# A change to a kernel

A Trainium2 kernel in raw Bass. Each change is traced through the code before it is run; then its result is given, and at the end why.

## The inputs

From the reference program:

~~~python
kernel_name = 'mk_xattn_ffn_d1_seqx_r4_08d96b'
~~~

The reference program's inputs, by name, type and shape:

~~~text
x: float32 [16, 256, 256]
ctx_1024: float32 [16, 256, 256]
L0_xattn_w_q: float32 [256, 256]
L0_xattn_w_k: float32 [256, 256]
L0_xattn_w_v: float32 [256, 256]
L0_xattn_w_o: float32 [256, 256]
L0_ffn_q_node_w: float32 [15, 256]
L0_ffn_q_node_b: float32 [15]
L0_ffn_q_w1: float32 [16, 256, 64]
L0_ffn_q_b1: float32 [16, 64]
L0_ffn_q_w2: float32 [16, 64, 256]
L0_ffn_q_b2: float32 [16, 256]
L0_ffn_k_node_w: float32 [15, 256]
L0_ffn_k_node_b: float32 [15]
L0_ffn_k_w1: float32 [16, 256, 64]
L0_ffn_k_b1: float32 [16, 64]
L0_ffn_k_w2: float32 [16, 64, 256]
L0_ffn_k_b2: float32 [16, 256]
L0_ffn_v_node_w: float32 [15, 256]
L0_ffn_v_node_b: float32 [15]
L0_ffn_v_w1: float32 [16, 256, 64]
L0_ffn_v_b1: float32 [16, 64]
L0_ffn_v_w2: float32 [16, 64, 256]
L0_ffn_v_b2: float32 [16, 256]
~~~

## The kernel

This version passes the check below. Parts that the changes do not touch are left out, as marked.

~~~python
from contextlib import ExitStack
import concourse.bass as bass
import numpy as np
from concourse import mybir
FP, BF, FR, I32 = mybir.dt.float32, mybir.dt.bfloat16, mybir.dt.float32r, mybir.dt.int32
ALU, ACT, AX = mybir.AluOpType, mybir.ActivationFunctionType, mybir.AxisListType
P = 128
NB, S, D = 16, 256, 256
T = S // P
C = D // P
NH = 16
DK = D // NH
HQ = 32 // DK
PARTS = 4
KS = PARTS * DK
TREES, LEAVES, NODES, HID = 3, 16, 15, 64
TL = TREES * LEAVES
RUN = P
NTOK = NB * S
BLOCKS = (NTOK - LEAVES) // RUN + LEAVES
BLOCKS += -BLOCKS % 8
ROWS = BLOCKS * RUN
EPS = 1e-5
WIDE = 3
Q_FACTOR = (2.0 ** 126, 2.0 ** 80, 2.0 ** 34), (2.0 ** -12, 2.0 ** -58, 2.0 ** -104)
K_FACTOR = (-2.0 ** -103, -2.0 ** -57, -2.0 ** -11), (-2.0 ** 35, -2.0 ** 81, -2.0 ** 127)
KN = KS + (P + WIDE - 1) // WIDE
KM = KN + 2
SC = DK ** -0.5
SC2 = D ** -0.5
PAIRS = NH // 2
STACKS = 3
UNLOADS = 16 * 4
LAG = 3
RING = 3
SLOTS = 0, 1, 2, 4, 5, 6
NAL = 25
NPLACE = 20
PIECES = 4
FIRST = 8
U = 4
UP = 8
KB = 9
KFIRST = 5
GATHER_FROM = 14
XB = 8
QB = XB // 2
AHEAD = 2
TABLE2 = 3, 7
PAIRB = BLOCKS // 2
QUADB = BLOCKS // 4
W2, B1 = C * HID, C * HID + D
WROW = B1 + 1
def build(nc, x, ctxT, wqT, wkT, wvT, woT, nodeT, nodeb, leafw1, leafw2, out):
    ctx = ExitStack()
    scope = ExitStack()
    with ctx:
        def sb(name, shape, dt=FP, at=ctx):
            return at.enter_context(nc.sbuf_tensor(name, shape, dt))
        def sem(name):
            return ctx.enter_context(nc.semaphore(name))
        def sems(name, n=2):
            return [sem(f"{name}{i}") for i in range(n)]
        xs_dram = [nc.dram_tensor(f"xs_dram{t}", [ROWS, D], FP, kind="Internal").ap() for t in range(TREES)]
        parts_dram = [nc.dram_tensor(f"parts_dram{i}", [2, C, 2, P, S], FP, kind="Internal").ap() for i in range(2)]
        ys_dram = [nc.dram_tensor(f"ys_dram{t}", [ROWS, D], FP, kind="Internal").ap() for t in range(TREES)]
        x1_dram = nc.dram_tensor("x1_dram", [NTOK, D], FP, kind="Internal").ap()
# ... lines 68 to 84 left out
        pgno = sb("pgno", [P, 1])
        rk, over, jump, base, row, own = (sb(n, [P, T, TL]) for n in ("rk", "over", "jump", "base", "row", "own"))
        placef, place48 = sb("placef", [P, T * TREES]), sb("place48", [P, T * TREES])
        place_i, page_i = sb("place_i", [P, T * TREES], I32), sb("page_i", [P, T * TREES], I32)
        leafcol = sb("leafcol", [P, TREES])
        leafdiag = sb("leafdiag", [P, TREES, BLOCKS], BF)
        blockleaf = sb("blockleaf", [P, TREES * BLOCKS], I32)
        pairs = [ctx.enter_context(nc.psum_tensor(f"banks{i}", [P, 2, 512], FP)) for i in range(4)]
        banks = [pairs[i // 2][:, i % 2, :] for i in range(8)]
        def at(name, shape, dt=FP):
            return sb(name, shape, dt, scope)
        wq, wk = (at(n, [P, C, D]) for n in ("wq", "wk"))
        xt = [at(f"xt{i}", [P, T, D]) for i in range(2)]
        ct = [at(f"ct{i}", [P, C, S]) for i in range(2)]
        xn = [at(f"xn{i}", [P, T, D]) for i in range(2)]
        xnT = at("xnT", [P, C * S])
        q_hi, q_lo, k_hi, k_lo = ([at(f"{n}{i}", [P, C, S], FR) for i in range(2)]
                                  for n in ("q_hi", "q_lo", "k_hi", "k_lo"))
        q4, k4 = [], []
        for i in range(2):
            q4.append(at(f"q4{i}", [P, NH, S], FR))
            k4.append(at(f"k4{i}", [P, NH, S], FR))
        wv, wo = (at(n, [P, C, D]) for n in ("wv", "wo"))
        ndT = at("ndT", [P, C, TREES * NODES])
        ndb = at("ndb", [P, T, TREES * NODES])
        xr = [at(f"xr{i}", [P, T, D]) for i in range(2)]
        vp = [at(f"vp{i}", [P, T, NH, 32]) for i in range(2)]
        pt = at("pt", [P, NH, 384])
        mneg = [at(f"mneg{i}", [P, T, NH]) for i in range(2)]
        m_hi, m_lo = at("m_hi", [P, S], FR), at("m_lo", [P, S], FR)
        kf, qf = m_hi[KS:P, :].bitcast(FP), m_lo[KS:P, :].bitcast(FP)
        nd = [at(f"nd{i}", [P, C * S]) for i in range(HQ)]
        rden = [at(f"rden{i}", [P, T * C * 4]) for i in range(HQ)]
        arow = at("arow", [P, T, D])
        aT = at("aT", [P, C * S])
        x1 = [at(f"x1{i}", [P, T, D]) for i in range(2)]
        xn2T = at("xn2T", [P, C * S])
        st1, st2 = at("st1", [P, T, 6]), at("st2", [P, T, 6])
        mv1, mv2 = at("mv1", [P, T, 2]), at("mv2", [P, T, 2])
        ve1, ve2, rs1, rs2 = (at(n, [P, T]) for n in ("ve1", "ve2", "rs1", "rs2"))
        mhalf = at("mhalf", [P, T])
        sc = at("sc", [P, T, TREES * NODES])
        g2 = at("g2", [P, T * TREES, NODES, 2])
        l2, l3 = at("l2", [P, T * TREES, 4]), at("l3", [P, T * TREES, 8])
        oh = [at(f"oh{i}", [P, T * TREES * LEAVES], BF) for i in range(2)]
        xn2s = [at(f"xn2s{i}", [P, T, D]) for i in range(RING)]
        b2raw, zero = at("b2raw", [P, TREES, D]), at("zero", [P, 3 * D])
        scope.close()
        tables = sb("tables", [P, 2 * LEAVES * WROW])
        wl = [wl0[:]] + [tables[:, t * LEAVES * WROW:(t + 1) * LEAVES * WROW].rearrange("p (l n) -> p l n", l=LEAVES)
                         for t in range(2)]
        wb1 = [sb(f"wb1{i}", [P, 2, W2]) for i in range(UP)]
        wb2 = [sb(f"wb2{i}", [P, WROW - W2]) for i in range(UP)]
        xb = [sb(f"xb{i}", [P, 4, D]) for i in range(QB)]
        xbT = [sb(f"xbT{i}", [P, C, 4, P]) for i in range(2)]
        hT = [sb(f"hT{i}", [P, 2, P]) for i in range(2)]
        yb = [sb(f"yb{i}", [P, 4, D]) for i in range(QB)]
        q_all, k_all = (sb(n, [P, NB, T * D]) for n in ("q_all", "k_all"))
        carved = [0]
        def carve(n, *shape):
            first = carved[0]
            carved[0] += n
            assert carved[0] <= 2 * LEAVES * WROW
            part = tables[:, first:first + n]
            return part.rearrange("p (t d) -> p t d", t=shape[0]) if shape else part
        vr = [carve(T * D, T) for _ in range(U)]
        qT, kT = ([carve(C * S) for _ in range(2)] for _ in "qk")
        pr = [carve(T * S, T) for _ in range(2)]
        prT = [carve(T * S, T) for _ in range(2)]
        m2, mb2, sum2, rsum2 = ([carve(T) for _ in range(2)] for _ in range(4))
        x1r = [carve(T * D, T) for _ in range(U)]
        res = [carve(T * D, T) for _ in range(U)]
        consts, weights, vp_ones = sem("consts"), sem("weights"), sem("vp_ones")
        ident_ok, ones_ok, wq_in, wk_in = (sem(n) for n in "ident_ok ones_ok wq_in wk_in".split())
        wt_late = sems("wt_late", TREES)
        x_in, c_in, xr_in = sems("x_in"), sems("c_in"), sems("xr_in")
        zeroed_first, zeroed = sem("zeroed_first"), sems("zeroed")
        (stats1, aggr1, var1, rstd1, xn_done, xnT_ps, xnT_sb, q_ps, qh_sb, ql_sb, k_ps, kh_sb, kl_sb,
         v_ps, v_sb, s_ps, max_sb, mT_ps, mh_sb, ml_sb, st_ps, exp_sb, pv_ps, nd_sb, ndT_ps, rden_sb, a_sb, aT_ps, aT_sb,
         wo_ps, x1_sb, stats2, aggr2, var2, rstd2, xn2_sb, xn2T_ps, xn2T_sb, node_ps, sc_sb,
         g_step, lvl2, lvl3, oh_sb, rank_ps, alloc, alloc_const) = (
            sem(n) for n in
            ("stats1 aggr1 var1 rstd1 xn_done xnT_ps xnT_sb q_ps qh_sb ql_sb k_ps kh_sb kl_sb "
             "v_ps v_sb s_ps max_sb mT_ps mh_sb ml_sb st_ps exp_sb pv_ps nd_sb ndT_ps rden_sb a_sb aT_ps aT_sb "
             "wo_ps x1_sb stats2 aggr2 var2 rstd2 xn2_sb xn2T_ps xn2T_sb node_ps sc_sb "
             "g_step lvl2 lvl3 oh_sb rank_ps alloc alloc_const").split())
        stacked = [sems(f"stacked_r{r}_") for r in range(4)]
        unloaded = sems("unloaded")
        passed = sem("passed")
        m_row, k_factor, q_factor = sem("m_row"), sem("k_factor"), sem("q_factor")
        k_rows, q_rows = sems("k_rows"), sems("q_rows")
        x1_out = sems("x1_out")
        owned_sb, leafcol_sb, leafdiag_sb, leaf_ps, leaves = (
            sem(n) for n in "owned_sb leafcol_sb leafdiag_sb leaf_ps leaves".split())
        scat = [sems(f"scat{t}_", RING) for t in range(TREES)]
        (xbT_ps, xbT_sb, h_ps, h_sb, y_ps, y_sb, w_cp, b2_zero, b2_in, b2_hi, b2_lo, b2_sb, pmod_sb, sel_sb2) = (
            sem(n) for n in ("xbT_ps xbT_sb h_ps h_sb y_ps y_sb w_cp b2_zero b2_in b2_hi b2_lo b2_sb pmod_sb "
                             "sel_sb2").split())
        xb_in, y_out = sems("xb_in", QB), sems("y_out", QB)
        xb_first = sem("xb_first")
        q_in, k_in, k_late = sem("q_in"), sem("k_in"), sems("k_late", (NB - KFIRST + 1) // 2)
# ... lines 186 to 190 left out
        def ge(eng, semaphore, value):
            if not isinstance(value, int) or value > 0:
                eng.wait_ge(semaphore, value)
        def apart(eng):
            eng.sem_inc(passed)
        def pipeline(step):
            for b in range(NB + 3):
                step(b, b // 2, b % 2)
        def zero_from(b):
            return 3 * (b + 2) if b <= 4 else 18 + 2 * (b - 4)
        def by_page(ap):
            return ap.rearrange("(s g) d -> s g d", g=BLOCKS)
        def al(m, k):
            return NAL * m + k
        def scattered(eng, tree, m):
            eng.wait_ge(scat[tree][m % RING], 16 * T * (m // RING + 1))
        def lag(b):
            return LAG + 1 if b < NB - 1 else LAG
        def st_banks(b, p):
            return S_BANKS if PAIRS * b + p >= PAIRS * (NB - 2) + 5 and p % 2 == 1 else ST_BANKS
        def has(b, k):
            return 0 <= b + k < NB
        def upto(b, k):
            return min(b + k + 1, NB)
        def ge_edge(eng, semaphore, b, k):
            ge(eng, semaphore, upto(b, k))
        NCONST = 3
        WARM, FILL, FILL_K, FILL_X = 36, 6, 24, 8
        IDLE = 14, 24, 30, 8, 16, 70, 12
        NALC = 11
        S_BANKS, ST_BANKS, W_BANKS, G6, G7 = pairs[0], pairs[1], banks[4:6], banks[6], banks[7]
        block = ctx.enter_context(nc.Block())
        @block.sync
        def _(sp):
            def load_x(b, s):
                ge(sp, xn_done, T * (b - 1))
                sp.dma_start(xt[s][:], x[bass.ds(b * S, S), :].rearrange("(t p) d -> p t d", p=P)).then_inc(x_in[s], 16)
            def load_c(b, s):
                ge(sp, v_ps, b - 1)
                sp.dma_start(ct[s][:], ctxT[bass.ds(b * D, D), :].rearrange("(c p) k -> p c k", p=P)).then_inc(c_in[s], 16)
            def load_xr(b, s):
                ge(sp, x1_sb, b - 1)
                sp.dma_start(xr[s][:], x[bass.ds(b * S, S), :].rearrange("(t p) d -> p t d", p=P)).then_inc(xr_in[s], 16)
            def landed(n):
                return 16 * STACKS * n
            def unload(b, n, s, m):
                hi, lo, hi_sem, lo_sem = ((q_hi, q_lo, qh_sb, ql_sb), (k_hi, k_lo, kh_sb, kl_sb))[m]
                if m == 0:
                    for r in range(4):
                        ge(sp, stacked[r][s], landed(n))
                sp.wait_ge(hi_sem, b + 1)
                sp.wait_ge(lo_sem, b + 1)
                for r, part in enumerate((hi, lo)):
                    sp.dma_start(parts_dram[s][m, :, r].rearrange("c p k -> p c k"), part[s][:].bitcast(FP)).then_inc(unloaded[s], 16)
            def stack(b, s, r, ms=(0, 1)):
                ge(sp, st_ps, PAIRS * (b - 2) + 2 * r + 2)
                c, par = r // HQ, r % HQ
                hs = slice(4 * r, 4 * r + 4)
                for m, full in enumerate((q4, k4)):
                    if m in ms and m == 0:
                        src = parts_dram[s][m, c].rearrange("r (d e n) k -> e (r d) (n k)", e=HQ, n=4)[par]
                        sp.dma_start(full[s][0:KS, hs, :].bitcast(FP).rearrange("p h k -> p (h k)"),
                                     src.unsqueeze(1).to_broadcast([2 * DK, 2, 4 * S])).then_inc(stacked[r][s], 16)
                    if m in ms and m == 1:
                        src = parts_dram[s][m, c].rearrange("r (d e n) k -> e d r (n k)", e=HQ, n=4)[par]
                        for x in range(2):
                            sp.dma_start(full[s][2 * DK * x:2 * DK * (x + 1), hs, :].bitcast(FP).rearrange("p h k -> p (h k)"),
                                         src).then_inc(stacked[r][s], 16)
            def zero_pages(b):
                k = 3 if b <= 3 else 2
                done = zeroed_first if b <= 3 else zeroed[b % 2]
                for tree in range(TREES):
                    sp.dma_start(by_page(xs_dram[tree])[:, zero_from(b):zero_from(b + 1), :],
                                 zero[:, 0:k * D].rearrange("p (r d) -> p r d", d=D)).then_inc(done, 16)
            def zero_after(b):
                sp.wait_ge(zeroed[b % 2], 16 * TREES * ((b - 4) // 2))
                zero_pages(b)
            def load_table(t, k):
                ls = slice(k * LEAVES // PIECES, (k + 1) * LEAVES // PIECES)
                sp.dma_start(wl[t][:, ls, 0:W2], leafw1[t, :, ls, :]).then_inc(wt_late[t], 16)
                for half in (0, HID):
                    sp.dma_start(wl[t][half:half + HID, ls, W2:WROW], leafw2[t, 0:HID, ls, :]).then_inc(wt_late[t], 16)
            def first_weights(k):
                ls = slice(k * LEAVES // FIRST, (k + 1) * LEAVES // FIRST)
                sp.dma_start(wl0[:, ls, 0:W2], leafw1[0, :, ls, :]).then_inc(wt_late[0], 16)
                for half in (0, HID):
                    sp.dma_start(wl0[half:half + HID, ls, W2:WROW], leafw2[0, 0:HID, ls, :]).then_inc(wt_late[0], 16)
                if k == 0:
                    sp.wait_ge(b2_zero, 1)
                    for row in range(0, P, 32):
                        sp.dma_start(b2raw[row:row + LEAVES, :, :],
                                     leafw2[:, HID, :, 0:D].rearrange("t l d -> l t d")).then_inc(b2_in, 16)
            def step(b, n, u):
                if b == NB - 1:
                    sp.wait_ge(ml_sb, b + 1)
                    sp.wait_ge(st_ps, PAIRS * (b - 1))
                    sp.dma_start(q4[u][KN + 1:KM, :, :].bitcast(FP), m_lo[0:NH, :].bitcast(FP)).then_inc(m_row, 16)
                if has(b, 3):
                    load_x(b + 3, 1 - u)
                if has(b, 1):
                    stack(b + 1, 1 - u, 2)
                if has(b, 1):
                    stack(b + 1, 1 - u, 3)
                if has(b, 2):
                    unload(b + 2, n + 1, u, 0)
                if b <= NB:
                    zero_pages(b)
                if b == NB + 1:
                    zero_after(b + 1)
                if has(b, -1):
                    load_xr(b - 1, 1 - u)
                if has(b, -2):
                    ge(sp, x1_sb, b - 1)
                    sp.dma_start(x1_dram[bass.ds((b - 2) * S, S), :].rearrange("(t p) d -> p t d", p=P),
                                 x1[u][:]).then_inc(x1_out[u], 16)
                if has(b, 2):
                    sp.wait_ge(unloaded[u], UNLOADS * (n + 1) + 16 * 2)
                    unload(b + 2, n + 1, u, 1)
                    stack(b + 2, u, 0, ms=(0,))
                    sp.wait_ge(unloaded[u], UNLOADS * (n + 2))
                    stack(b + 2, u, 0, ms=(1,))
                if has(b, 3):
                    load_c(b + 3, 1 - u)
# ... lines 314 to 357 left out
            def quad_rows(ap, q):
                return by_page(ap)[:, 4 * q:4 * q + 4, :]
            def load_quad(q):
                if q % QUADB == 0:
                    for m in range(NB - RING, NB):
                        scattered(sp, q // QUADB, m)
                ge(sp, xbT_ps, q - QB + 1)
                rows = quad_rows(xs_dram[q // QUADB], q % QUADB)
                if q == 0:
                    sp.dma_start(xb[0][:, 0:2, :], rows[:, 0:2, :]).then_inc(xb_first, 16)
                    sp.dma_start(xb[0][:, 2:4, :], rows[:, 2:4, :]).then_inc(xb_in[0], 16)
                else:
                    sp.dma_start(xb[q % QB][:], rows).then_inc(xb_in[q % QB], 16)
            def store_quad(q):
                sp.wait_ge(y_sb, q + 1)
                sp.dma_start(quad_rows(ys_dram[q // QUADB], q % QUADB), yb[q % QB][:]).then_inc(y_out[q % QB], 16)
# ... lines 374 to 385 left out
            def rows(ap, b):
                return ap[bass.ds(b * S, S), :].rearrange("(t p) d -> p t d", p=P)
            def load_x1r(i, u):
                b = i * U + u
                ge(sp, res_sb, T * (b - U + 1))
                sp.dma_start(x1r[u][:], rows(x1_dram, b)).then_inc(x1r_in[u], 16)
            def store_final(i, u):
                b = i * U + u
                sp.wait_ge(res_sb, T * (b + 1))
                sp.dma_start(rows(out, b), res[u][:]).then_inc(r_out[u], 16)
# ... lines 396 to 409 left out
        def _(pe):
            mm = nc.tensor.matmul
            def project(ps, w, actT):
                for o in range(C):
                    for c in range(C):
                        last = mm(ps[:, o * S:o * S + S], w[:, c, o * P:o * P + P], actT(c),
                                  start=(c == 0), stop=(c == C - 1))
                return last
            def scores(b, n, u, j):
                if j % 2 == 0:
                    pe.wait_ge(stacked[j // 2][1 - u], 16 * STACKS * (n + 1 + u))
                if j == 0 and b == 0:
                    pe.wait_ge(k_rows[1], 1)
                    pe.wait_ge(q_rows[1], 1)
                ge(pe, max_sb, PAIRS * (b + 1) + j)
                for e in range(2):
                    t, ps, q, k = 2 * j + e, S_BANKS[:, e, :], q4[1 - u], k4[1 - u]
                    mm(ps[:, 0:S], q[0:KN, t, P:S], k[0:KN, t, :], start=True, stop=True)
                    last = mm(ps[:, S:S + P], q[0:KN, t, 0:P], k[0:KN, t, 0:P], start=True, stop=True)
                last.then_inc(s_ps, 1)
            def scores_T(b, u, p):
                if p == 0:
                    pe.wait_ge(m_row, 32 * (b + 1))
                turn = PAIRS * b + p
                ge(pe, exp_sb, turn if turn < PAIRS * (NB - 2) + 5 else turn - 1)
                for e in range(2):
                    t, ps, q, k = 2 * p + e, st_banks(b, p)[:, e, :], q4[u], k4[u]
                    mm(ps[:, 0:S], k[0:KM, t, 0:P], q[0:KM, t, :], start=True, stop=True)
                    last = mm(ps[:, S:S + P], k[0:KM, t, P:S], q[0:KM, t, P:S], start=True, stop=True)
                last.then_inc(st_ps, 1)
# ... lines 440 to 454 left out
            def rows_of(b, par):
                pe.wait_ge(nd_sb, HQ * (b - 1) + par + 1)
                for t in range(T):
                    for c in range(C):
                        last = nc.tensor.transpose(W_BANKS[par][:, (t * C + c) * P:(t * C + c) * P + P],
                                                   nd[par][:, c * S + t * P:c * S + t * P + P], ident[:])
                last.then_inc(ndT_ps, 1)
            def rank(b, u):
                pe.wait_ge(oh_sb, b - 2)
                ge(pe, ml_sb, upto(b, 0))
                o = oh[1 - u]
                mm(G6[:, 128:128 + TL], trib[:], o[:, 0:TL], start=True, stop=True)
                mm(G6[:, 192:192 + TL], trib[:], o[:, TL:2 * TL], start=True, stop=False)
                mm(G6[:, 192:192 + TL], onesb[:], o[:, 0:TL], start=False, stop=True)
                mm(G6[:, 256:256 + TL], onesb[:], o[:, 0:TL], start=True, stop=False)
                mm(G6[:, 256:256 + TL], onesb[:], o[:, TL:2 * TL], start=False, stop=True
                   ).then_inc(rank_ps, 1)
            def maxima_T(b, u):
                pe.wait_ge(max_sb, PAIRS * (b + 1))
                ge(pe, xnT_sb, upto(b, 2))
                ge_edge(pe, sc_sb, b, -3)
                for t in range(T):
                    last = nc.tensor.transpose(G6[0:NH, t * P:t * P + P], mneg[u][:, t, :], ident[:])
                last.then_inc(mT_ps, 1)
            def warm(n):
                for _ in range(n):
                    mm(S_BANKS[:, 0, 0:P], onesb[:], onesb[:], start=True, stop=True)
            def step(b, n, u):
                for j in range(PAIRS):
# ... lines 484 to 517 left out
                    if j == 3 and has(b, 2):
                        pe.wait_ge(c_in[u], 16 * (n + 2))
                        pe.wait_ge(qh_sb, b + 3)
                        pe.wait_ge(ql_sb, b + 3)
# ... lines 522 to 543 left out
                    if j == 5 and has(b, 1):
                        pe.wait_ge(c_in[1 - u], 16 * (n + 1 + u))
                        pe.wait_ge(kh_sb, upto(b, 2))
                        pe.wait_ge(kl_sb, upto(b, 2))
# ... lines 548 to 605 left out
            def transpose_in(b):
                pe.wait_ge(xn_done, T * (b + 1))
                ge(pe, xnT_sb, b)
                for t in range(T):
                    for c in range(C):
                        last = nc.tensor.transpose(G6[:, c * S + t * P:c * S + t * P + P],
                                                   xn[b % 2][:, t, c * P:c * P + P], ident[:])
                last.then_inc(xnT_ps, 1)
            def ramp():
                pe.wait_ge(ones_ok, 1)
                warm(WARM)
                pe.wait_ge(c_in[0], 16)
                pe.wait_ge(wk_in, 16)
                project(W_BANKS[0], wk, lambda c: ct[0][:, c, :]).then_inc(k_ps, 1)
# ... lines 620 to 625 left out
                project(G7, wq, lambda c: xnT[:, c * S:c * S + S]).then_inc(q_ps, 1)
                pe.wait_ge(c_in[1], 16)
                project(W_BANKS[1], wk, lambda c: ct[1][:, c, :]).then_inc(k_ps, 1)
                transpose_in(1)
# ... lines 630 to 650 left out
            pe.wait_ge(leafdiag_sb, TREES)
            pe.wait_ge(x1_sb, NB)
            mm(G7[:, 0:TREES * BLOCKS], onesb[:], leafdiag[:].rearrange("p r b -> p (r b)"),
               start=True, stop=True).then_inc(leaf_ps, 1)
            warm(IDLE[6])
            Q = TREES * QUADB
# ... lines 657 to 669 left out
            def block_h(q):
                pe.wait_ge(xbT_sb, q + 1)
                pe.wait_ge(w_cp, 8 * (q + 1))
                ge(pe, y_sb, 2 * (q // 2) - 1)
                for r in range(2):
                    for c in range(C):
                        for e in range(2):
                            last = mm(banks[4 + q % 2][e * HID:(e + 1) * HID, r * P:r * P + P],
                                      wb1[(2 * q + r) % UP][:, e, c * HID:c * HID + HID], xbT[q % 2][:, c, 2 * e + r, :],
                                      start=(c == 0), stop=(c == C - 1))
                last.then_inc(h_ps, 1)
# ... lines 681 to 710 left out
            def transposes(i, u):
# ... lines 712 to 717 left out
                for ps, src, done, free in ((banks[0], q_all, tq_ps, qT_sb), (banks[1], k_all, tk_ps, kT_sb)):
                    ge(pe, free, b)
                    for t in range(T):
                        for c in range(C):
                            last = nc.tensor.transpose(ps[:, c * S + t * P:c * S + t * P + P],
                                                       src[:, b, t * D + c * P:t * D + c * P + P], ident[:])
                    last.then_inc(done, 1)
            def scores(i, u):
                b, w = i * U + u, u % 2
                pe.wait_ge(qT_sb, b + 1)
                pe.wait_ge(kT_sb, b + 1)
                ge(pe, e2_sb, T * (b - 1))
                for t in range(T):
                    for c in range(C):
                        last = mm(banks[2 + w][:, t * S:t * S + S], qT[w][:, c * S + t * P:c * S + t * P + P],
                                  kT[w][:, c * S:c * S + S], start=(c == 0), stop=(c == C - 1))
                last.then_inc(s2_ps, 1)
            def probs_T(i, u):
                b, w = i * U + u, u % 2
                pe.wait_ge(e2_sb, T * (b + 1))
                ge(pe, pT_sb, b - 1)
                for qt in range(T):
                    for kt in range(T):
                        last = nc.tensor.transpose(banks[4 + w][:, kt * S + qt * P:kt * S + qt * P + P],
                                                   pr[w][:, qt, kt * P:kt * P + P], ident[:])
                last.then_inc(pT_ps, 1)
            def values(i, u):
                b, w = i * U + u, u % 2
                pe.wait_ge(pT_sb, b + 1)
                pe.wait_ge(v_in[u], 32 * (i + 1))
                ge(pe, res_sb, T * (b - 1))
                for t in range(T):
                    for kt in range(T):
                        last = mm(banks[6 + w][:, t * D:t * D + D], prT[w][:, kt, t * P:t * P + P], vr[u][:, kt, :],
                                  start=(kt == 0), stop=(kt == T - 1))
                last.then_inc(o_ps, 1)
            def finals(i, more):
                for u in range(U):
                    if u + 2 < U or more:
                        transposes(i + (u + 2) // U, (u + 2) % U)
                    probs_T(i, u)
                    if u + 1 < U or more:
                        scores(i + (u + 1) // U, (u + 1) % U)
                    if i * U + u > 0:
                        values((i * U + u - 1) // U, (u - 1) % U)
# ... lines 763 to 771 left out
        def _(act):
            def exps(b, p):
                act.wait_ge(st_ps, PAIRS * b + p + 1)
                if p % 2 == 0:
                    ge(act, pv_ps, 4 * (b - 1) + p // 2 + 1)
                nc.scalar.activation(pt[:, 2 * p:2 * p + 2, :], st_banks(b, p)[:, :, 0:S + P], ACT.Exp,
                                     scale=SC).then_inc(exp_sb, 1)
            def weighed(b, par):
                act.wait_ge(pv_ps, 4 * (b - 1) + 3 + par)
                ge(act, ndT_ps, HQ * (b - 2) + par + 1)
                nc.scalar.copy(nd[par][:], W_BANKS[par][:]).then_inc(nd_sb, 1)
# ... lines 783 to 831 left out
            for t in range(T):
                act.dma_start(ndb[:, t, :], nodeb.to_broadcast([P, TREES * NODES])).then_inc(weights, 16)
            def high(part, ps, ready, count, done):
                act.wait_ge(ready, count)
                nc.scalar.copy(part[:].rearrange("p c k -> p (c k)"), ps[:]).then_inc(done, 1)
            def ramp():
                act.wait_ge(k_factor, 8)
# ... lines 839 to 854 left out
            def copy_xT(q):
                act.wait_ge(xbT_ps, q + 1)
                ge(act, h_ps, q - 1)
                nc.scalar.copy(xbT[q % 2][:].rearrange("p c m k -> p c (m k)"), pairs[q % 2][:]).then_inc(xbT_sb, 1)
            def relu(q):
                act.wait_ge(h_ps, q + 1)
                ge(act, y_ps, q - 1)
                for r in range(2):
                    nc.scalar.activation(hT[q % 2][:, r, :], banks[4 + q % 2][:, r * P:r * P + P], ACT.Relu,
                                         bias=wb2[(2 * q + r) % UP][:, D:D + 1]).then_inc(h_sb, 1)
            def copy_y(q):
                act.wait_ge(y_ps, q + 1)
                ge(act, y_out[q % QB], 16 * (q // QB))
                nc.scalar.copy(yb[q % QB][:].rearrange("p (e r) d -> p e (r d)", e=2), pairs[2 + q % 2][:]).then_inc(y_sb, 1)
            Q = TREES * QUADB
# ... lines 870 to 882 left out
            def copy_qT(i, u):
                b = i * U + u
                act.wait_ge(tq_ps, b + 1)
                ge(act, s2_ps, b - 1)
                nc.scalar.copy(qT[u % 2][:], banks[0][:]).then_inc(qT_sb, 1)
            def exps(i, u):
                b, w = i * U + u, u % 2
                act.wait_ge(mb2_sb, b + 1)
                ge(act, pT_ps, b - 1)
                ge(act, rs2_sb, b - 1)
                for t in range(T):
                    nc.scalar.activation(pr[w][:, t, :], banks[2 + w][:, t * S:t * S + S], ACT.Exp, scale=SC2,
                                         bias=mb2[w][:, t:t + 1], accum_out=sum2[w][:, t:t + 1]).then_inc(e2_sb, 1)
            def finals(i, more):
                for u in range(U):
                    if u + 2 < U or more:
                        copy_qT(i + (u + 2) // U, (u + 2) % U)
                    if u + 1 < U or more:
                        exps(i + (u + 1) // U, (u + 1) % U)
            copy_qT(0, 0)
            exps(0, 0)
            copy_qT(0, 1)
            finals(0, True)
            for i in range(1, NB // U - 1):
                finals(i, True)
            finals(NB // U - 1, False)
        @block.vector
        def _(v):
            def norm_in(b, n, s):
                v.wait_ge(x_in[s], 16 * (n + 1))
                for t in range(T):
                    nc.vector.bn_stats(st1[:, t, :], xt[s][:, t, :]).then_inc(stats1, 1)
                v.wait_ge(stats1, T * (b + 1))
                ge(v, rstd1, b)
                apart(v)
                for t in range(T):
                    nc.vector.bn_aggr(mv1[:, t, :], st1[:, t, :]).then_inc(aggr1, 1)
            def norm_out(b, s):
                v.wait_ge(rstd1, b + 1)
                ge(v, xnT_ps, b - 1)
                for t in range(T):
                    nc.vector.tensor_scalar(xn[s][:, t, :], xt[s][:, t, :], mv1[:, t, 0:1], rs1[:, t:t + 1],
                                            ALU.subtract, ALU.mult).then_inc(xn_done, 1)
            def divide(b, par):
                v.wait_ge(ndT_ps, HQ * (b - 1) + par + 1)
                heads = W_BANKS[par][:].rearrange("p (m c) -> p m c", c=32)
                nc.vector.reciprocal(rden[par][:], heads[:, :, DK]).then_inc(rden_sb, 1)
                v.wait_ge(rden_sb, HQ * (b - 1) + par + 1)
                ge(v, aT_ps, b - 1)
                nc.vector.tensor_tensor(arow[:].rearrange("p t (c e g k) -> p (t c) e g k", c=C, e=HQ, g=4)[:, :, par],
                                        heads.rearrange("p (x g) c -> p x g c", g=4)[:, :, :, 0:DK],
                                        rden[par][:].rearrange("p (x g) -> p x g", g=4).unsqueeze(3).to_broadcast(
                                            [P, T * C, 4, DK]),
                                        ALU.mult).then_inc(a_sb, 1)
            def low_part(b, u, hi, lo, hi_sem, lo_sem):
                v.wait_ge(hi_sem, b + 3)
                nc.vector.tensor_tensor(lo[u][:].rearrange("p c k -> p (c k)"), G7[:],
                                        hi[u][:].bitcast(FP).rearrange("p c k -> p (c k)"),
                                        ALU.subtract).then_inc(lo_sem, 1)
            def residual(b, n, u):
                v.wait_ge(wo_ps, b - 1)
                v.wait_ge(xr_in[u], 16 * n)
                ge(v, x1_out[u], 16 * (n - 1))
                ge(v, xn2_sb, T * (b - 2))
                nc.vector.tensor_tensor(x1[u][:].rearrange("p t d -> p (t d)"), G7[:],
                                        xr[u][:].rearrange("p t d -> p (t d)"), ALU.add).then_inc(x1_sb, 1)
            def max_rows(b):
                v.wait_ge(mT_ps, b + 1)
                ge(v, m_row, 32 * b)
                nc.vector.tensor_copy(m_hi[0:NH, :], G6[0:NH, 0:S]).then_inc(mh_sb, 1)
                v.wait_ge(mh_sb, b + 1)
                nc.vector.tensor_tensor(m_lo[0:NH, :], G6[0:NH, 0:S], m_hi[0:NH, :].bitcast(FP), ALU.subtract).then_inc(ml_sb, 1)
            def residual_stats(b, u):
                v.wait_ge(x1_sb, b - 1)
                for t in range(T):
                    nc.vector.bn_stats(st2[:, t, :], x1[u][:, t, :]).then_inc(stats2, 1)
                v.wait_ge(stats2, T * (b - 1))
                ge(v, rstd2, b - 2)
                apart(v)
                for t in range(T):
                    nc.vector.bn_aggr(mv2[:, t, :], st2[:, t, :]).then_inc(aggr2, 1)
# ... lines 964 to 1021 left out
            def output_bias(t):
                if t == 0:
                    v.wait_ge(b2_in, 16 * 4)
                    nc.vector.tensor_scalar(pmod_i[:], pgno_i[:], 5, None, ALU.logical_shift_right).then_inc(pmod_sb, 1)
                    v.wait_ge(pmod_sb, 1)
                    nc.vector.scalar_tensor_tensor(pmod[:], pmod_i[:], -32.0, pgno[:], ALU.mult, ALU.add).then_inc(pmod_sb, 1)
                nc.vector.tensor_copy(b2t[:, t, :], b2raw[:, t, :]).then_inc(b2_hi, 1)
                v.wait_ge(b2_hi, t + 1)
                nc.vector.tensor_tensor(b2raw[:, t, :], b2raw[:, t, :], b2t[:, t, :].bitcast(FP), ALU.subtract).then_inc(b2_lo, 1)
                v.wait_ge(b2_lo, t + 1)
                for row in (32, 96):
                    nc.vector.tensor_copy(b2t[row:row + 32, t, :], b2raw[row:row + 32, t, :]).then_inc(b2_sb, 1)
            def tree(b, n, u):
                v.wait_ge(node_ps, b - 1)
                nc.vector.tensor_tensor(sc[:], G6[:, 0:128].rearrange("p (t m) -> p t m", t=T)[:, :, 0:TREES * NODES],
                                        ndb[:], ALU.add).then_inc(sc_sb, 1)
                v.wait_ge(sc_sb, b - 1)
                scr = sc[:].rearrange("p t (r m) -> p (t r) m", m=NODES)
# ... lines 1040 to 1042 left out
                R = T * TREES
                src = g2[:, :, 0, :]
                for lvl, (dst, done) in enumerate(((l2[:], lvl2), (l3[:], lvl3),
# ... lines 1046 to 1051 left out
                    nc.vector.tensor_tensor(dst.rearrange("p r (m e) -> p r m e", e=2),
                                            src.unsqueeze(3).to_broadcast([P, R, m, 2]),
                                            g2[:, :, m - 1:2 * m - 1, :], ALU.mult).then_inc(done, 1)
                    if done is not oh_sb:
                        v.wait_ge(done, b - 1)
                    src = dst
            def allocate(m, j):
                s = m % 2
                tt, ts, stt = nc.vector.tensor_tensor, nc.vector.tensor_scalar, nc.vector.scalar_tensor_tensor
                def by_half(tile):
                    return tile[:].unsqueeze(1).to_broadcast([P, T, TL])
                if j == 3:
# ... lines 1064 to 1067 left out
                    tt(rk[:], G6[:, 128:256].rearrange("p (t m) -> p t m", t=T)[:, :, 0:TL], by_half(cnt[s]),
                       ALU.add).then_inc(alloc, 1)
                    stt(cnt_i[:], G6[:, 256:256 + TL], float(RUN - 1), cnt[s][:], ALU.add, ALU.add).then_inc(alloc, 1)
                    tt(cnt[1 - s][:], G6[:, 256:256 + TL], cnt[s][:], ALU.add).then_inc(alloc, 1)
                if j == 4:
                    v.wait_ge(alloc, al(m, 2))
# ... lines 1074 to 1077 left out
                    v.wait_ge(alloc, al(m, 6))
                    nc.vector.tensor_tensor_scan(npsum[:], smask[:], npg[:], 0.0, ALU.mult, ALU.add).then_inc(alloc, 1)
                if j == 5:
                    v.wait_ge(alloc, al(m, 7))
                    last = ends[s][:].rearrange("p (r l) -> p r l", l=LEAVES)[:, :, LEAVES - 1:LEAVES]
                    tt(ends[1 - s][:].rearrange("p (r l) -> p r l", l=LEAVES), npsum[:].rearrange("p (r l) -> p r l", l=LEAVES),
                       last.to_broadcast([P, TREES, LEAVES]), ALU.add).then_inc(alloc, 1)
                    v.wait_ge(alloc, al(m, 8))
                    tt(first[:], ends[1 - s][:], npg[:], ALU.subtract).then_inc(alloc, 1)
# ... lines 1087 to 1090 left out
                if j == 6:
                    v.wait_ge(alloc, al(m, 11))
                    tt(jump[:], over[:], by_half(delta), ALU.mult).then_inc(alloc, 1)
                    v.wait_ge(alloc, al(m, 12))
                    tt(base[:], jump[:], by_half(shift[s]), ALU.add).then_inc(alloc, 1)
                    v.wait_ge(alloc, al(m, 13))
                    stt(row[:], base[:], float(RUN), rk[:], ALU.mult, ALU.add).then_inc(alloc, 1)
                    v.wait_ge(alloc, al(m, 14))
                    tt(own[:].rearrange("p t m -> p (t m)"), row[:].rearrange("p t m -> p (t m)"), oh[s][:],
                       ALU.mult).then_inc(alloc, 1)
                    v.wait_ge(alloc, al(m, 15))
                    nc.vector.tensor_reduce(placef[:],
                                            own[:].rearrange("p t (r l) -> p (t r) l", l=LEAVES),
                                            axis=AX.X, op=ALU.add).then_inc(alloc, 1)
                    v.wait_ge(alloc, al(m, 16))
                    nc.vector.tensor_copy(place_i[:], placef[:]).then_inc(alloc, 1)
# ... lines 1107 to 1110 left out
                    stt(place[:, m * T * TREES:(m + 1) * T * TREES], page_i[:], float(1 - RUN * BLOCKS), place48[:],
                        ALU.mult, ALU.add).then_inc(alloc, 1)
                    stt(dstep[:], npg[:], 0.0, delta[:], ALU.is_gt, ALU.mult).then_inc(alloc, 1)
                    ts(inside0[:], first[:], pgno[:, 0:1], None, ALU.is_le).then_inc(alloc, 1)
                    v.wait_ge(alloc, al(m, 21))
                    tt(shift[1 - s][:], shift[s][:], dstep[:], ALU.add).then_inc(alloc, 1)
                    v.wait_ge(alloc, al(m, 22))
                    stt(inside1[:], ends[1 - s][:], pgno[:, 0:1], inside0[:], ALU.is_gt, ALU.mult).then_inc(alloc, 1)
                    v.wait_ge(alloc, al(m, 24))
                    tt(owner[:], owner[:], inside1[:], ALU.add).then_inc(alloc, 1)
            def low(hi, lo, ps, hi_sem, count, lo_sem):
                v.wait_ge(hi_sem, count)
                nc.vector.tensor_tensor(lo[:].rearrange("p c k -> p (c k)"), ps[:],
                                        hi[:].bitcast(FP).rearrange("p c k -> p (c k)"), ALU.subtract).then_inc(lo_sem, 1)
            def first_maxima(j):
                v.wait_ge(s_ps, j + 1)
                two = ST_BANKS if j % 2 else S_BANKS
                for t, cols in ((1, slice(0, S)), (0, slice(S, S + P))):
                    last = nc.vector.tensor_reduce(mneg[0][:, t, 2 * j:2 * j + 2], two[:, :, cols],
                                                   axis=AX.X, op=ALU.max, negate=True)
                last.then_inc(max_sb, 1)
# ... lines 1132 to 1154 left out
            nc.vector.tensor_reduce(leafcol[:], owned[:].rearrange("p (r l) -> p r l", l=LEAVES), axis=AX.X,
                                    op=ALU.add).then_inc(leafcol_sb, 1)
            v.wait_ge(leafcol_sb, 1)
            for r in range(TREES):
# ... lines 1159 to 1165 left out
            def take_weights(tree, i, u):
                q, r = u // 2, u % 2
                if u == 0:
                    v.load(leaf_of, blockleaf[0:1, bass.ds(2 * XB * i, 2 * XB)])
                if r == 0:
                    ge(v, y_ps, i * QB + q - UP // 2 + 1)
                for e in range(2):
                    half, page = slice(e * HID, (e + 1) * HID), 4 * q + 2 * e + r
                    leaf = v.snap(leaf_of[page], min_val=0, max_val=LEAVES - 1)
                    here = wl[tree][:, bass.ds(leaf, 1), :].rearrange("p o n -> p (o n)")
                    nc.vector.tensor_copy(wb1[u % UP][:, e, :], here[:, 0:W2]).then_inc(w_cp, 1)
                    nc.vector.tensor_copy(wb2[u % UP][half, :], here[half, W2:WROW]).then_inc(w_cp, 1)
            leaf_of = [v.alloc_register(f"leaf_of{n}") for n in range(2 * XB)]
            K = PAIRB // XB
# ... lines 1180 to 1186 left out
            def copy_kT(i, u):
                b = i * U + u
                v.wait_ge(tk_ps, b + 1)
                ge(v, s2_ps, b - 1)
                nc.vector.tensor_copy(kT[u % 2][:], banks[1][:]).then_inc(kT_sb, 1)
            def maxima(i, u):
                b, w = i * U + u, u % 2
                v.wait_ge(s2_ps, b + 1)
                nc.vector.tensor_reduce(m2[w][:], banks[2 + w][:].rearrange("p (t k) -> p t k", t=T), axis=AX.X,
                                        op=ALU.max, negate=True).then_inc(m2_sb, 1)
                v.wait_ge(m2_sb, b + 1)
                ge(v, e2_sb, T * (b - 1))
                nc.vector.tensor_scalar(mb2[w][:], m2[w][:], SC2, None, ALU.mult).then_inc(mb2_sb, 1)
            def copy_pT(i, u):
                b, w = i * U + u, u % 2
                v.wait_ge(pT_ps, b + 1)
                ge(v, o_ps, b - 1)
                nc.vector.tensor_copy(prT[w][:].rearrange("p t k -> p (t k)"), banks[4 + w][:]).then_inc(pT_sb, 1)
                ge(v, res_sb, T * (b - 1))
                nc.vector.reciprocal(rsum2[w][:], sum2[w][:]).then_inc(rs2_sb, 1)
            def finish(i, u):
                b, w = i * U + u, u % 2
                v.wait_ge(rs2_sb, b + 1)
                v.wait_ge(o_ps, b + 1)
                v.wait_ge(x1r_in[u], 16 * (i + 1))
                ge(v, r_out[u], 16 * i)
                for t in range(T):
                    nc.vector.scalar_tensor_tensor(res[u][:, t, :], banks[6 + w][:, t * D:t * D + D],
                                                   rsum2[w][:, t:t + 1], x1r[u][:, t, :],
                                                   ALU.mult, ALU.add).then_inc(res_sb, 1)
            def finals(i, more):
                for u in range(U):
                    if u + 2 < U or more:
                        copy_kT(i + (u + 2) // U, (u + 2) % U)
                    copy_pT(i, u)
                    if u + 1 < U or more:
                        maxima(i + (u + 1) // U, (u + 1) % U)
                    if i * U + u > 0:
                        finish((i * U + u - 1) // U, (u - 1) % U)
# ... lines 1226 to 1234 left out
        def _(gp):
# ... lines 1236 to 1243 left out
            def half(ap, h):
                return ap[:, h * P:h * P + P]
# ... lines 1246 to 1261 left out
            def factors_q():
                pool.memset(qw, 0.0).then_inc(q_factor, 1)
                for i in range(WIDE):
                    gp.wait_ge(q_factor, 1 + 2 * i)
                    for h in range(T):
                        pool.affine_select(out=half(qw, h), in_=half(qw, h), compare_op=ALU.not_equal, fill=Q_FACTOR[h][i],
                                           base=WIDE * KS - i, pattern=[[1, P]], channel_multiplier=-WIDE
                                           ).then_inc(q_factor, 1)
            factors_k()
            def late_consts():
                for tile, value in ((cnt[0], 0.0), (pages[0], 0), (ends[0], 0.0), (shift[0], 0.0), (owner, 0.0), (smask, 1.0)):
                    pool.memset(tile[:], value).then_inc(alloc_const, 1)
                pool.iota(pgno_i[:], pattern=[[0, 1]], base=0, channel_multiplier=1).then_inc(alloc_const, 1)
                pool.iota(lidx_i[:], pattern=[[0, TREES], [1, LEAVES]], base=0, channel_multiplier=0).then_inc(alloc_const, 1)
                gp.wait_ge(alloc_const, 8)
                pool.memset(smask[:].rearrange("p (r l) -> p r l", l=LEAVES)[:, :, 0:1], 0.0).then_inc(alloc_const, 1)
                pool.tensor_copy(pgno[:], pgno_i[:]).then_inc(alloc_const, 1)
                pool.tensor_copy(lidx[:], lidx_i[:]).then_inc(alloc_const, 1)
                gp.wait_ge(alloc_const, 11)
                pool.memset(b2raw[:], 0.0).then_inc(b2_zero, 1)
                gp.wait_ge(b2_zero, 1)
            def rsqrt(b, aggr, mv, ve, var_sem, rs, rstd_sem, prev_read):
                gp.wait_ge(aggr, T * (b + 1))
                ge(gp, *prev_read)
                apart(gp)
                pool.tensor_scalar(ve[:], mv[:, :, 1], EPS, None, ALU.add).then_inc(var_sem, 1)
                gp.wait_ge(var_sem, b + 1)
                pool.tensor_tensor(rs[:], ve[:], mhalf[:], ALU.pow).then_inc(rstd_sem, 1)
            def scatter(m, tree, ts=range(T)):
                if m == 0:
                    gp.wait_ge(zeroed_first, 16 * TREES * 6)
                else:
                    gp.wait_ge(zeroed[(m + 3) % 2], 16 * TREES * ((m + 1) // 2))
                gp.wait_ge(alloc, al(m, NPLACE))
                for t in ts:
                    k = (m * T + t) * TREES + tree
                    gp.indirect_dma_start(xs_dram[tree], bass.IndirectOffsetOnAxis(ap=place[:, k:k + 1], axis=0),
                                          xn2s[m % RING][:, t, :], None).then_inc(scat[tree][m % RING], 16)
# ... lines 1300 to 1315 left out
            LAST_SCATTERS = (((NB - 4, 1), (NB - 4, 2), (NB - 3, 0)),
                             ((NB - 3, 1), (NB - 3, 2), (NB - 2, 0)),
                             ((NB - 1, 0),))
            def ramp():
# ... lines 1320 to 1324 left out
                pool.memset(trib[:], 1.0).then_inc(consts, 1)
                pool.memset(zero[:], 0.0).then_inc(consts, 1)
                gp.wait_ge(consts, 2)
                pool.affine_select(out=trib[:], in_=trib[:], compare_op=ALU.is_gt, fill=0.0, base=0,
# ... lines 1329 to 1354 left out
            for s in range(2):
                gp.wait_ge(x1_out[s], 16 * (NB // 2))
            def gather_row(tree, t, rows_all, done):
                m = t * TREES + tree
                gp.indirect_dma_start(rows_all[:, t // T, (t % T) * D:(t % T) * D + D], None, ys_dram[tree],
                                      bass.IndirectOffsetOnAxis(ap=place[:, m:m + 1], axis=0)).then_inc(done, 16)
            def after_sixth(e):
                q, sixth = e // 6 * 2, e % 6
                if sixth < 2:
                    gp.wait_ge(xbT_ps, min(q + 3 + sixth, TREES * QUADB))
                elif sixth < 4:
                    gp.wait_ge(y_ps, q + sixth - 1)
                else:
                    gp.wait_ge(h_ps, min(q + sixth - 1, TREES * QUADB))
# ... lines 1369 to 1376 left out
            def late_row(n):
                gather_row(1, KB * T + n, k_all, k_late[(KB + n // T - KFIRST) // 2])
            def v_row(b, t):
                i, u = b // U, b % U
                if t == 0:
                    ge(gp, o_ps, b - U + 1)
                    ge(gp, v_in[u], 32 * i)
                m = (b * T + t) * TREES + TREES - 1
                gp.indirect_dma_start(vr[u][:, t, :], None, ys_dram[TREES - 1],
                                      bass.IndirectOffsetOnAxis(ap=place[:, m:m + 1], axis=0)
                                      ).then_inc(v_in[u], 16)
# ... lines 1388 to 1403 left out
def kernel(**a):
# ... lines 1405 to 1414 left out
    def by_dim(w):
        return w.reshape(D, C, NH // C, DK).transpose(0, 1, 3, 2).reshape(D, D)
# ... lines 1417 to 1426 left out
    args = {k: nc.dram_tensor(k, v.shape, mybir.dt.from_np(v.dtype), kind="ExternalInput").ap()
            for k, v in arrays.items()}
    out = nc.dram_tensor("out", (NTOK, D), FP, kind="ExternalOutput").ap()
# ... lines 1430 to 1433 left out
~~~

## The check

Each version is built for the chip and then run in the instruction-level simulator with its race detector on. The run must end, and the outputs must be finite and agree with the reference within bounds. A version can fail by a data race, a semaphore race, a deadlock, NaN or inf, wrong values, a read of memory that it has not written, or a refusal by the build. The simulator fills memory that was never written with NaN and refuses most reads of bytes that still belong to an earlier tile.

## Change 1, to the kernel above

~~~diff
--- before.py
+++ after.py
@@ -33,6 +33,7 @@
 UNLOADS = 16 * 4
 LAG = 3
 RING = 3
+XR = 6
 SLOTS = 0, 1, 2, 4, 5, 6
 NAL = 25
 NPLACE = 20
@@ -94,7 +95,7 @@
         def at(name, shape, dt=FP):
             return sb(name, shape, dt, scope)
         wq, wk = (at(n, [P, C, D]) for n in ("wq", "wk"))
-        xt = [at(f"xt{i}", [P, T, D]) for i in range(2)]
+        xt = [at(f"xt{i}", [P, T, D]) for i in range(XR)]
         ct = [at(f"ct{i}", [P, C, S]) for i in range(2)]
         xn = [at(f"xn{i}", [P, T, D]) for i in range(2)]
         xnT = at("xnT", [P, C * S])
@@ -107,7 +108,6 @@
         wv, wo = (at(n, [P, C, D]) for n in ("wv", "wo"))
         ndT = at("ndT", [P, C, TREES * NODES])
         ndb = at("ndb", [P, T, TREES * NODES])
-        xr = [at(f"xr{i}", [P, T, D]) for i in range(2)]
         vp = [at(f"vp{i}", [P, T, NH, 32]) for i in range(2)]
         pt = at("pt", [P, NH, 384])
         mneg = [at(f"mneg{i}", [P, T, NH]) for i in range(2)]
@@ -157,7 +157,7 @@
         consts, weights, vp_ones = sem("consts"), sem("weights"), sem("vp_ones")
         ident_ok, ones_ok, wq_in, wk_in = (sem(n) for n in "ident_ok ones_ok wq_in wk_in".split())
         wt_late = sems("wt_late", TREES)
-        x_in, c_in, xr_in = sems("x_in"), sems("c_in"), sems("xr_in")
+        x_in, c_in = sems("x_in"), sems("c_in")
         zeroed_first, zeroed = sem("zeroed_first"), sems("zeroed")
         (stats1, aggr1, var1, rstd1, xn_done, xnT_ps, xnT_sb, q_ps, qh_sb, ql_sb, k_ps, kh_sb, kl_sb,
          v_ps, v_sb, s_ps, max_sb, mT_ps, mh_sb, ml_sb, st_ps, exp_sb, pv_ps, nd_sb, ndT_ps, rden_sb, a_sb, aT_ps, aT_sb,
@@ -224,13 +224,11 @@
         def _(sp):
             def load_x(b, s):
                 ge(sp, xn_done, T * (b - 1))
-                sp.dma_start(xt[s][:], x[bass.ds(b * S, S), :].rearrange("(t p) d -> p t d", p=P)).then_inc(x_in[s], 16)
+                ge(sp, x1_sb, b - XR + 1)
+                sp.dma_start(xt[b % XR][:], x[bass.ds(b * S, S), :].rearrange("(t p) d -> p t d", p=P)).then_inc(x_in[s], 16)
             def load_c(b, s):
                 ge(sp, v_ps, b - 1)
                 sp.dma_start(ct[s][:], ctxT[bass.ds(b * D, D), :].rearrange("(c p) k -> p c k", p=P)).then_inc(c_in[s], 16)
-            def load_xr(b, s):
-                ge(sp, x1_sb, b - 1)
-                sp.dma_start(xr[s][:], x[bass.ds(b * S, S), :].rearrange("(t p) d -> p t d", p=P)).then_inc(xr_in[s], 16)
             def landed(n):
                 return 16 * STACKS * n
             def unload(b, n, s, m):
@@ -297,8 +295,6 @@
                     zero_pages(b)
                 if b == NB + 1:
                     zero_after(b + 1)
-                if has(b, -1):
-                    load_xr(b - 1, 1 - u)
                 if has(b, -2):
                     ge(sp, x1_sb, b - 1)
                     sp.dma_start(x1_dram[bass.ds((b - 2) * S, S), :].rearrange("(t p) d -> p t d", p=P),
@@ -911,7 +907,7 @@
             def norm_in(b, n, s):
                 v.wait_ge(x_in[s], 16 * (n + 1))
                 for t in range(T):
-                    nc.vector.bn_stats(st1[:, t, :], xt[s][:, t, :]).then_inc(stats1, 1)
+                    nc.vector.bn_stats(st1[:, t, :], xt[b % XR][:, t, :]).then_inc(stats1, 1)
                 v.wait_ge(stats1, T * (b + 1))
                 ge(v, rstd1, b)
                 apart(v)
@@ -921,7 +917,7 @@
                 v.wait_ge(rstd1, b + 1)
                 ge(v, xnT_ps, b - 1)
                 for t in range(T):
-                    nc.vector.tensor_scalar(xn[s][:, t, :], xt[s][:, t, :], mv1[:, t, 0:1], rs1[:, t:t + 1],
+                    nc.vector.tensor_scalar(xn[s][:, t, :], xt[b % XR][:, t, :], mv1[:, t, 0:1], rs1[:, t:t + 1],
                                             ALU.subtract, ALU.mult).then_inc(xn_done, 1)
             def divide(b, par):
                 v.wait_ge(ndT_ps, HQ * (b - 1) + par + 1)
@@ -941,11 +937,10 @@
                                         ALU.subtract).then_inc(lo_sem, 1)
             def residual(b, n, u):
                 v.wait_ge(wo_ps, b - 1)
-                v.wait_ge(xr_in[u], 16 * n)
                 ge(v, x1_out[u], 16 * (n - 1))
                 ge(v, xn2_sb, T * (b - 2))
                 nc.vector.tensor_tensor(x1[u][:].rearrange("p t d -> p (t d)"), G7[:],
-                                        xr[u][:].rearrange("p t d -> p (t d)"), ALU.add).then_inc(x1_sb, 1)
+                                        xt[(b - 2) % XR][:].rearrange("p t d -> p (t d)"), ALU.add).then_inc(x1_sb, 1)
             def max_rows(b):
                 v.wait_ge(mT_ps, b + 1)
                 ge(v, m_row, 32 * b)
~~~

### Trace

1. The diff, in order.
   - It adds `XR = 6`.
   - `xt` grows from 2 to 6 tiles of `[P, T, D]`.
   - The two `xr` tiles go, and with them `xr_in`.
   - `load_x` gains `ge(sp, x1_sb, b - XR + 1)` and writes `xt[b % XR]`.
   - `load_xr` and its call go.
   - `norm_in` and `norm_out` read `xt[b % XR]`.
   - `residual` drops its `xr_in` wait and adds `xt[(b - 2) % XR]` to `G7`.
   - PSUM banks and operand shapes are unchanged.

2. Is a slot freed before it is overwritten? `load_x(b, s)` writes slot b % 6, last held by block b-6. The residual for block m runs in `residual(m + 2, ...)` and is increment m+1 of `x1_sb`. Block 6 needs `x1_sb >= 1`, which is block 0's residual. Block 10 (slot 4) needs 5, which is block 4. Block 15 (slot 3) needs 10, which is block 9. The norm reads of block b-6 are older than `xn_done >= T * (b - 1)`. The increments sit on the reading instructions, so the slot is free of readers.

3. Does the residual read landed data? The lost wait was `v.wait_ge(xr_in[u], 16 * n)`. The Vector queue has already passed `v.wait_ge(x_in[s], 16 * (n + 1))` in `norm_in` for the same block. That wait covers this load, because the following load on the same semaphore is held by `xn_done`. For example, load 4 on `x_in[0]` waits for `xn_done >= 6`, past norm_out(2), which follows load 2's arrival. The full count of 16 per DMA is therefore exact, and no partial counts mix.

4. Are the values the same? `load_xr` used the same `x[bass.ds(b * S, S), :]` rearrangement. `norm_out` writes `xn`, not `xt`, so the raw x remains. `residual(2)` reads slot 0, `residual(9)` reads slot 1 (block 7), and `residual(17)` reads slot 3 (block 15). All match.

5. Can the new wait close a cycle? In step b, SP issues `load_x(b + 3, 1 - u)`, needing `x1_sb >= b - 2`. In step b-1 the same queue had `ge(sp, x1_sb, b - 1)` with b replaced by b-1, that is b-2, before the x1 store. At b = 3 the need is 1, and step 2 already waited for 1. At b = 12 the need is 10, and step 11 waited for 10. The added wait is already satisfied each time, so it gives no deadlock. Removing the `load_xr` wait of `x1_sb >= b - 1` takes no order from the x1 store, which carries its own wait.

6. Operands: `xt` is an fp32 SBUF tile and `G7` is PSUM, so the Vector add has a single PSUM tensor input, which is allowed. The flattened shape is `[P, 512]` on both sides.

7. Space. One tile of T * D fp32 is 2048 bytes per partition. Phase one goes from four such tiles to six, which is +4096. The sum of the `scope` tiles after the change is:
   - `wq, wk` 4096; `xt` 12288 (16384); `ct` 4096 (20480); `xn` 4096 (24576); `xnT` 2048 (26624)
   - eight hi/lo tiles 16384 (43008); `q4`, `k4` 65536 (108544); `wv, wo` 4096 (112640)
   - `ndT, ndb` 720 (113360); `vp` 8192 (121552); `pt` 24576 (146128); `mneg` 256 (146384)
   - `m_hi, m_lo` 2048 (148432); `nd` 4096 (152528); `rden` 128 (152656); `arow, aT` 4096 (156752)
   - `x1` 4096 (160848); `xn2T` 2048 (162896); statistics 168 (163064)
   - `sc` 360, `g2` 720, `l2, l3` 288, `oh` 384 (164816); `xn2s` 6144 (170960); `b2raw, zero` 6144 (177104)

   Before the change it was 173008.

8. Phase two reuses that space after `scope.close()`: `tables` 49280, `wb1` 8192, `wb2` 8224, `xb` 16384, `xbT` 8192, `hT` 2048, `yb` 16384, `q_all, k_all` 65536. That is 174240. The old peak was this phase; the new peak is phase one, 2864 bytes higher.

9. What stays allocated beside both? Lines 68 to 84 are left out, so these shapes are inferred from use.
   - `wl0` 16 * 385 * 4 = 24640; `b2t` 3072; `ident` 512; `trib, onesb` 512
   - `rk` to `own` 2304; `place` 384; the four place/page tiles 96; `pgno` and its kin 16; `leafcol` 12; `leafdiag` 288 with BLOCKS = 48; `blockleaf` 576
   - 192-byte rows: `cnt`, `pages`, `ends`, `shift` twice each, and `cnt_i, npsum, npg, smask, first, delta, dstep, inside0, inside1, owner, owned, lidx, lidx_i`, which is 21 rows or 4032

   The total is 36444. The bias selection tile and the factor tiles `qw` and its partner may add to this.

10. Against the limit: the Trainium skill (SBUF — State Buffer) gives 224 KiB minus 16 KiB of descriptor scratch, about 208 KiB or 212992 bytes. Before: 174240 + 36444 = 210684, which fits with 2308 to spare for unseen tiles. After: 177104 + 36444 = 213548, which is 556 bytes over before any unseen tile is counted. The weak point is the inferred persistent shapes and the exact limit.

11. Does the shifted overlay matter too? `tables` covers bytes 0 to 49280 of the scope. `xt` now spans 4096 to 16384 there, and `residual` reads it until block 15. The old `xr` began at 105168, outside `tables`. If `load_table(1, k)` were issued after the last norm but before `x1_sb` reaches 16, it would overwrite live x. Its calls and their waits lie in left-out lines, so this stays open and is not counted as found.

12. Weighing: ring arithmetic, arrival, reuse and progress all close by printed lines. The riskiest new access, the late read of `xt[(b - 2) % XR]`, is guarded against the next load by `ge(sp, x1_sb, b - XR + 1)`. What remains is the allocation, which is met first, at build time, and comes out above the limit by the inferred sum. The overlay under `tables` ranks second, as a possible race. The forecast is a refusal by the build for lack of SBUF space, with moderate confidence.

Verdict before the run: the build refuses it (chance of passing: 35 in 100).

### Result

The version was refused by the build.

~~~text
AssertionError: ran out of SBUF while allocating tensor zero (dt.float32[128, 768]); need 3072B, have 1152B (base=228192, top=229344)
  line 1425, in kernel: build(nc, **args, out=out)
  line 131, in build: b2raw, zero = at("b2raw", [P, TREES, D]), at("zero", [P, 3 * D])
  line 96, in at: return sb(name, shape, dt, scope)
  line 60, in sb: return at.enter_context(nc.sbuf_tensor(name, shape, dt))
~~~

## Trying a fix

Step 10 found this fault: `zero` needs 3072 bytes at base=228192, but top=229344 leaves 1152, so `XR = 6` overshoots by 1920. One repeated `D` row in `zero` saves 2048. Step 11's overlay risk is likely, so four `xt` tiles move to the place of `xr`.

~~~diff
--- before.py
+++ after.py
@@ -96,5 +96,5 @@
             return sb(name, shape, dt, scope)
         wq, wk = (at(n, [P, C, D]) for n in ("wq", "wk"))
-        xt = [at(f"xt{i}", [P, T, D]) for i in range(XR)]
+        xt = [at(f"xt{i}", [P, T, D]) for i in range(4, XR)]
         ct = [at(f"ct{i}", [P, C, S]) for i in range(2)]
         xn = [at(f"xn{i}", [P, T, D]) for i in range(2)]
@@ -109,4 +109,5 @@
         ndT = at("ndT", [P, C, TREES * NODES])
         ndb = at("ndb", [P, T, TREES * NODES])
+        xt = [at(f"xt{i}", [P, T, D]) for i in range(4)] + xt
         vp = [at(f"vp{i}", [P, T, NH, 32]) for i in range(2)]
         pt = at("pt", [P, NH, 384])
@@ -129,5 +130,5 @@
         oh = [at(f"oh{i}", [P, T * TREES * LEAVES], BF) for i in range(2)]
         xn2s = [at(f"xn2s{i}", [P, T, D]) for i in range(RING)]
-        b2raw, zero = at("b2raw", [P, TREES, D]), at("zero", [P, 3 * D])
+        b2raw, zero = at("b2raw", [P, TREES, D]), at("zero", [P, D])
         scope.close()
         tables = sb("tables", [P, 2 * LEAVES * WROW])
@@ -260,5 +261,5 @@
                 for tree in range(TREES):
                     sp.dma_start(by_page(xs_dram[tree])[:, zero_from(b):zero_from(b + 1), :],
-                                 zero[:, 0:k * D].rearrange("p (r d) -> p r d", d=D)).then_inc(done, 16)
+                                 zero[:].unsqueeze(1).to_broadcast([P, k, D])).then_inc(done, 16)
             def zero_after(b):
                 sp.wait_ge(zeroed[b % 2], 16 * TREES * ((b - 4) // 2))
~~~

`zero` now needs 1024 of the 1152 bytes, leaving 128. Its DMA source repeats one row `k` times, while destinations and counts stay the same. The layout before `vp` keeps its old offsets; the two `xt` tiles under `tables` last hold blocks 10 and 11, and blocks 12 to 15 lie beyond it. Remaining risks are a left-out reader of the wider `zero` and left-out waits against the moved tiles. Passing is likelier than not. Chance of passing: 77 in 100.

The patched version failed with a semaphore race.

~~~text
SemaphoreRace: SP (I-724) increments semaphore 115:zeroed0 from 288 to 304 and is not ordered after Pool (I-12058)'s wait for it >= 288, which can be met by SP (I-702) (incremented it to 256), SP (I-703) (incremented it to 272), SP (I-704) (incremented it to 288) and also by SP (I-703) (incremented it to 272), SP (I-704) (incremented it to 288) and this update: on hardware the wait may pass after either.
~~~

### A second try, on top of the first

The run shows that the space fault is gone; a fault it hid now shows. `zeroed[0]` reaches 288 with `zero_pages(14)`, the sixth even block, and `scatter(11)` on Pool waits for 288. The first DMA of `zero_pages(16)` then makes it 304. SP last waited on its own `unloaded` transfers in step 13, so no printed wait puts the 288 before the 304. Earlier, `load_xr(13)` was queued behind `zero_pages(14)`; `residual(15)` waited for its arrival, and SP waited for that `x1_sb` count. That chain, which likely carried the order, went with `xr_in`. The repair can put block 16's increments after those the wait counted. `zero_after(16)` waits for 16 * 3 * 6 = 288 first. The printed block 18 already uses it.

~~~diff
--- before.py
+++ after.py
@@ -293,6 +293,8 @@
                 if has(b, 2):
                     unload(b + 2, n + 1, u, 0)
-                if b <= NB:
+                if b < NB:
                     zero_pages(b)
+                if b == NB:
+                    zero_after(b)
                 if b == NB + 1:
                     zero_after(b + 1)
~~~

SP now sees all 288 counts of `zeroed[0]` before it issues the increment to 304, so Pool's wait can be met only by the counted ones. The wait is on transfers SP issued itself in step 14 and earlier, so it closes no cycle, and totals stay the same. Blocks up to 15 follow the `unloaded` waits of steps up to 13. The remaining risk is another order that `xr_in` carried for left-out lines, or a hidden overlay race. Chance of passing: 80 in 100.

The patched version passed the check.

The run confirms both cures in the simulator; the patched version was not run on a chip. The smaller `zero` fits, and `zero_after(16)` restores the missing order without undoing the shared `xt` ring. SP gives up issuing block 16's zeroing before the counted transfers land. Moving four `xt` tiles guessed at left-out table loads; no run tested it alone, so its need is not proven.

## Why change 1 failed

Two rules decide the case. The first comes from the build's message: a tile must fit between base and top. Before the change the scope was 4096 bytes smaller, and `zero` ended 2176 bytes inside the top.

The second comes from the race report: a later increment of a semaphore must be ordered after the wait that does not count it, or after the increments which that wait counted. Before the change the arrival of `load_xr` carried that order. The Trainium skill's DMA page says that a completion increment lands only after every earlier write from the same engine, and it spreads a DMA over 128 partitions on all 16 engines. So `load_xr(13)`, queued behind `zero_pages(14)` and spread over the same engines, vouched for it on each of them. Dropping a load and its semaphore therefore also dropped an order between other instructions.

On a chip. The build refuses this version, so no program exists and nothing reaches a chip.

The trace in hindsight. The forecast was right. Steps 7 to 10 decided it: 4096 bytes more, phase one as the new peak, and a sum above the limit. Step 9 inferred the persistent shapes from left-out lines. Step 10 counted 556 bytes over before any unseen tile, which was a lower bound; the build found more.

Steps 3 and 5 looked at what the removed load meant for its data and for the x1 store. Neither asked which other order its arrival carried, and that was the second fault, hidden until the version could be built. Step 12 is therefore false where it says that only the allocation remains, with the overlay as a second doubt.

Step 11's overlay doubt is only partly answered. By the trace's unpadded sizes, the patched version keeps `xt[4]` and `xt[5]` under `tables` and puts the other four beyond it, and its check found no race there. Whether the failing version's layout would have raced was not run.

To carry over. When a ring buffer in a nearly full SBUF scope is deepened, add up every phase that shares the space in bytes. The phase that was not the peak before can become the one that overflows. When a load and its semaphore are removed, also trace which other increments their arrival kept in order.
